# Regrouping of destination tiles for the layer-1 edge sums, with a third held stretch per trip from tile 30 on

A Trainium2 kernel in raw Bass, reviewed for correctness before it was run.

## The reference

~~~python
import numpy as np
import jax
import jax.numpy as jnp
def _softmax(x, axis=-1):
    return jax.nn.softmax(x, axis=axis)
def _gelu(x):
    return jax.nn.gelu(x, approximate=True)
def _silu(x):
    return jax.nn.silu(x)
def _sigmoid(x):
    return jax.nn.sigmoid(x)
def _layernorm(x, axis=-1, eps=1e-05):
    m = jnp.mean(x, axis=axis, keepdims=True)
    v = jnp.var(x, axis=axis, keepdims=True)
    return (x - m) / jnp.sqrt(v + eps)
def _scatter_add(tgt, idx, src, axis=0):
    return tgt.at[idx].add(src)
def _segment_sum(src, seg, n):
    return jax.ops.segment_sum(src, seg, n)
kernel_name = 'mk_gnn_resnorm_d2_gnn_r8_638852'
def setup_inputs(seed: int=0):
    np.random.seed(seed)
    _w = jnp.asarray
    def _rec_inputs():
        import jax
        import jax.numpy as jnp
        _gk = jax.random.key(seed)
        x = -0.000202 + 1 * jax.random.normal(jax.random.fold_in(_gk, 1), (6250, 128), jnp.float32)
        src = jax.random.randint(jax.random.fold_in(_gk, 2), (200000,), 0, 6250, jnp.int32)
        dst = jax.random.randint(jax.random.fold_in(_gk, 3), (200000,), 0, 6250, jnp.int32)
        _o = jnp.argsort(dst, stable=True)
        src = src[_o]
        dst = dst[_o]
        edge_type_200 = jax.random.randint(jax.random.fold_in(_gk, 13), (200000,), 0, 200, jnp.int32)
        return (x, src, dst, edge_type_200)
    x, src, dst, edge_type_200 = _rec_inputs()
    def _L0_gnn_setup():
        import jax, jax.numpy as jnp
        import numpy as np
        N, E, D, R = (6250, 100000, 128, 200)
        key = jax.random.key(seed)
        ks = jax.random.split(key, 8)
        h = jax.random.normal(ks[0], (N, D), jnp.float32)
        emb_rel = jax.random.normal(ks[1], (R, D), jnp.float32)
        loop_weight = jax.random.normal(ks[2], (D, D), jnp.float32) * 0.05
        attn_fc_w = jax.random.normal(ks[3], (D, 3 * D), jnp.float32) * 0.05
        attn_fc2_w = jax.random.normal(ks[4], (1, D), jnp.float32) * 0.05
        src = jax.random.randint(ks[5], (E,), 0, N)
        dst = jax.random.randint(ks[6], (E,), 0, N)
        etype = jax.random.randint(ks[7], (E,), 0, R)
        return {'h': h, 'emb_rel': emb_rel, 'loop_weight': loop_weight, 'attn_fc_w': attn_fc_w, 'attn_fc2_w': attn_fc2_w, 'src': src, 'dst': dst, 'etype': etype}
    _L0_gnn_all = _L0_gnn_setup()
    _L0_gnn_in = {k: v for k, v in _L0_gnn_all.items() if k in ('emb_rel', 'loop_weight', 'attn_fc_w', 'attn_fc2_w')}
    del _L0_gnn_all
    def _L1_gnn_setup():
        import jax, jax.numpy as jnp
        import numpy as np
        N_NODES = 12500
        N_EDGES = 80000
        N_RELS = 200
        D = 128
        RRELU_SLOPE = (1.0 / 8.0 + 1.0 / 3.0) / 2.0
        def rrelu(x):
            return jnp.where(x >= 0, x, x * RRELU_SLOPE)
        def _layer(h, e_h, src, dst, iso_mask, norm, W_r, W_sl, W_el):
            self_msg = jnp.where(iso_mask[:, None], h @ W_el, h @ W_sl)
            msg = (e_h + h[src]) @ W_r
            agg = jax.ops.segment_sum(msg, dst, num_segments=h.shape[0])
            return rrelu(agg * norm + self_msg)
        key = jax.random.key(seed)
        ks = jax.random.split(key, 12)
        inp = {'ent_embed': jax.random.normal(ks[0], (N_NODES, D), dtype=jnp.float32), 'rel_embed': jax.random.normal(ks[1], (N_RELS, D), dtype=jnp.float32), 'norm': jax.random.uniform(ks[2], (N_NODES, 1), dtype=jnp.float32), 'src': jax.random.randint(ks[3], (N_EDGES,), 0, N_NODES), 'dst': jax.random.randint(ks[4], (N_EDGES,), 0, N_NODES), 'rel_id': jax.random.randint(ks[5], (N_EDGES,), 0, N_RELS)}
        scale = 1.0 / np.sqrt(D)
        for i, name in enumerate(['W_r1', 'W_sl1', 'W_el1', 'W_r2', 'W_sl2', 'W_el2']):
            inp[name] = jax.random.uniform(ks[6 + i], (D, D), dtype=jnp.float32, minval=-scale, maxval=scale)
        return inp
    _L1_gnn_all = _L1_gnn_setup()
    _L1_gnn_in = {k: v for k, v in _L1_gnn_all.items() if k in ('rel_embed', 'W_r1', 'W_sl1', 'W_el1', 'W_r2', 'W_sl2', 'W_el2')}
    del _L1_gnn_all
    return {'x': x, 'src': src, 'dst': dst, 'edge_type_200': edge_type_200, 'L0_gnn_emb_rel': _L0_gnn_in['emb_rel'], 'L0_gnn_loop_weight': _L0_gnn_in['loop_weight'], 'L0_gnn_attn_fc_w': _L0_gnn_in['attn_fc_w'], 'L0_gnn_attn_fc2_w': _L0_gnn_in['attn_fc2_w'], 'L1_gnn_rel_embed': _L1_gnn_in['rel_embed'], 'L1_gnn_W_r1': _L1_gnn_in['W_r1'], 'L1_gnn_W_sl1': _L1_gnn_in['W_sl1'], 'L1_gnn_W_el1': _L1_gnn_in['W_el1'], 'L1_gnn_W_r2': _L1_gnn_in['W_r2'], 'L1_gnn_W_sl2': _L1_gnn_in['W_sl2'], 'L1_gnn_W_el2': _L1_gnn_in['W_el2']}
def reference(x, src, dst, edge_type_200, L0_gnn_emb_rel, L0_gnn_loop_weight, L0_gnn_attn_fc_w, L0_gnn_attn_fc2_w, L1_gnn_rel_embed, L1_gnn_W_r1, L1_gnn_W_sl1, L1_gnn_W_el1, L1_gnn_W_r2, L1_gnn_W_sl2, L1_gnn_W_el2):
    import jax
    import jax.numpy as jnp
    def _L0_gnn_ref(h, emb_rel, loop_weight, attn_fc_w, attn_fc2_w, src, dst, etype):
        import jax, jax.numpy as jnp
        import numpy as np
        N, E, D, R = (6250, 100000, 128, 200)
        num_nodes = h.shape[0]
        Ws, Wd, Wr = jnp.split(attn_fc_w, 3, axis=1)
        hs = h[src]
        a = hs @ Ws.T + h[dst] @ Wd.T + emb_rel[etype] @ Wr.T
        e = jax.nn.leaky_relu((a @ attn_fc2_w.T)[:, 0], 0.01)
        m = jax.ops.segment_max(e, dst, num_segments=num_nodes)
        w = jnp.exp(e - m[dst])
        denom = jax.ops.segment_sum(w, dst, num_segments=num_nodes)
        alpha = w / denom[dst]
        agg = jax.ops.segment_sum(alpha[:, None] * hs, dst, num_segments=num_nodes)
        deg = jax.ops.segment_sum(jnp.ones_like(e), dst, num_segments=num_nodes)
        agg = jnp.where(deg[:, None] > 0, agg, h)
        return agg + h @ loop_weight
    def _L1_gnn_ref(ent_embed, rel_embed, norm, src, dst, rel_id, W_r1, W_sl1, W_el1, W_r2, W_sl2, W_el2):
        import jax, jax.numpy as jnp
        import numpy as np
        N_NODES = 12500
        N_EDGES = 80000
        N_RELS = 200
        D = 128
        RRELU_SLOPE = (1.0 / 8.0 + 1.0 / 3.0) / 2.0
        def rrelu(x):
            return jnp.where(x >= 0, x, x * RRELU_SLOPE)
        def _layer(h, e_h, src, dst, iso_mask, norm, W_r, W_sl, W_el):
            self_msg = jnp.where(iso_mask[:, None], h @ W_el, h @ W_sl)
            msg = (e_h + h[src]) @ W_r
            agg = jax.ops.segment_sum(msg, dst, num_segments=h.shape[0])
            return rrelu(agg * norm + self_msg)
        num_nodes = ent_embed.shape[0]
        e_h = rel_embed[rel_id]
        in_deg = jax.ops.segment_sum(jnp.ones_like(dst), dst, num_segments=num_nodes)
        iso_mask = in_deg == 0
        h = ent_embed
        for W_r, W_sl, W_el in [(W_r1, W_sl1, W_el1), (W_r2, W_sl2, W_el2)]:
            h = _layer(h, e_h, src, dst, iso_mask, norm, W_r, W_sl, W_el)
        return h
    deg = jnp.maximum(jax.ops.segment_sum(jnp.ones(dst.shape, jnp.float32), dst, num_segments=6250), 1.0)
    deg_isqrt = deg ** (-0.5)
    x = _layernorm(x + _L0_gnn_ref(x, L0_gnn_emb_rel, L0_gnn_loop_weight, L0_gnn_attn_fc_w, L0_gnn_attn_fc2_w, src, dst, edge_type_200), axis=-1)
    x = _layernorm(x + _L1_gnn_ref(x, L1_gnn_rel_embed, deg_isqrt[:, None], src, dst, edge_type_200, L1_gnn_W_r1, L1_gnn_W_sl1, L1_gnn_W_el1, L1_gnn_W_r2, L1_gnn_W_sl2, L1_gnn_W_el2), axis=-1)
    return x
_drawn_inputs = setup_inputs
def setup_inputs(seed=0):
    import zlib
    import numpy as np
    out = dict(_drawn_inputs(seed))
    spreads = {}
    factors = {}
    for name, (base, spread) in spreads.items():
        noise = np.random.default_rng([zlib.crc32(name.encode()), seed]).standard_normal(out[name].shape)
        drawn = base * np.exp(spread * noise) if base else spread * noise
        out[name] = jnp.asarray(drawn.astype(out[name].dtype))
    for name, factor in factors.items():
        out[name] = (out[name] * factor).astype(out[name].dtype)
    return out
~~~

## The kernel before

This version passed the check below.

Parts that the change does not touch are left out, as marked.

~~~python
from contextlib import ExitStack, contextmanager
import concourse.bass as bass
from concourse import mybir
F32 = mybir.dt.float32
BF16 = mybir.dt.bfloat16
I32 = mybir.dt.int32
I16 = mybir.dt.int16
ALU = mybir.AluOpType
ACT = mybir.ActivationFunctionType
AX = mybir.AxisListType.X
P = 128
N, D, R, E = 6250, 128, 200, 200000
R2 = R - P
TN = 125
NT = N // TN
PAIRS = NT // 2
C = 33
HC = C // 2
WIN = C * P
GRAN = 32
EP = 125
EW = E // EP
NS = EW // GRAN
HW = 132
CUTS = ((0, 112), (112, EP))
G = 5
KG = N // G
TG = TN // G
GC = 2
GW = GC * P // GRAN
GB = 128
NGB = -(-KG // GB)
KGP = NGB * GB
HI = NT
CW = G * HI
GROUPS = (4, 4, 4, 4, 3, 3, 3)
JB = max(GROUPS)
BT = len(GROUPS)
GROUP_AT = [sum(GROUPS[:j_]) for j_ in range(BT)]
BCH = JB * GC
HGR = 32
NHG = KGP // HGR
HNODES = HGR * G
XP = 25
NXP = NT // XP
QB = 4
QK = 4
QW = WIN // (QB * QK)
WMG = 3
NWM = C // WMG
ACC_AT = (0, 9, 19, C - 1)
NAC = len(ACC_AT)
BIG = 1e30
SHIFT = 128.0
TO_WHOLE = 12582912.0
NBK = 2
RD = 4
HS = HI + 2
HH = HS // 2
RD_WORDS = HH * TN
ND3 = 3 * D
SLOPE = (1.0 / 8.0 + 1.0 / 3.0) / 2.0
EPS = 1e-5
NBMAX = -(-E // WIN)
PADW = -(-(NBMAX * WIN) // P) - E // P + 1
PAD = P * PADW
NODST = 16383.0
GRP = 4
NG = -(-C // GRP)
TGRP = 8
NTG = -(-C // TGRP)
L0_LINKS = 37
GT = 4
NGR = -(-NT // GT)
HOTS = 26
NU = 4
SLEN = 3 * NU
STRETCH, DONE_U = {}, [0] * NGR
for t_ in range(6, NT):
    for k_ in range(2):
        best = None
        for g_ in range(NGR - 1):
            n_ = min(SLEN, t_ + 1 + k_ - DONE_U[g_])
            if GT * g_ + GT + 1 <= t_ and n_ >= 2 and STRETCH.get((t_, 0), (NGR,))[0] != g_ and (best is None or n_ > best[0]):
                best = (n_, g_)
        if best is not None:
            n_, g_ = best
            STRETCH[t_, k_] = (g_, DONE_U[g_], DONE_U[g_] + n_)
            DONE_U[g_] += n_
STRETCHES = list(STRETCH)
HELD, HELD_AT, HELD_TO = [], {}, {}
for key_ in STRETCHES:
    g_, u_, e_ = STRETCH[key_]
    for i_ in range(-(-(e_ - u_) // NU)):
        HELD_AT[key_ + (i_,)] = len(HELD)
        HELD.append((key_, g_, u_ + i_ * NU, min(u_ + i_ * NU + NU, e_)))
    HELD_TO[key_] = len(HELD)
def tiles_of(g):
    return range(GT * g, min(GT * g + GT, NT))
PIECES, GROUP_TO = [], []
for g_ in range(NGR):
    each_ = RD_WORDS // (TN * len(tiles_of(g_)))
    for u_ in range(DONE_U[g_], HS, each_):
        PIECES.append((0, g_, u_, min(u_ + each_, HS)))
    GROUP_TO.append(len(PIECES))
LOWER = len(PIECES)
for t_ in range(NT):
    PIECES += [(1, t_, 0, HH), (1, t_, HH, HS)]
assert EP * EW == E and NS * GRAN == EW and NT * TN == N and KG * G == N and TG * G == TN and sum(GROUPS) == TG and JB <= 4
assert QB * QK * QW == WIN and QW % C == 0 and CW <= 256 and NXP * XP == NT and NBMAX * WIN <= E + PAD
SEQ = {}
for k_ in range(QK):
    SEQ["dr", 0, k_] = len(SEQ)
SEQ["types", 0] = len(SEQ)
SEQ["turned", 0] = len(SEQ)
for t_ in range(NT):
    if t_ + 1 < NT:
        for k_ in range(QK):
            SEQ["dr", t_ + 1, k_] = len(SEQ)
    if t_ == 0:
        SEQ["types", 1] = len(SEQ)
        SEQ["turned", 1] = len(SEQ)
        for b_ in range(NGB):
            SEQ["idx", b_] = len(SEQ)
    for j_ in range(BT):
        SEQ["cnt", t_, j_] = len(SEQ)
        if 1 <= t_ < NT - 1 and j_ == 2:
            SEQ["types", t_ + 1] = len(SEQ)
        if 1 <= t_ < NT - 1 and j_ == 3:
            SEQ["turned", t_ + 1] = len(SEQ)
    SEQ["node", t_] = len(SEQ)
class Chain:
    def __init__(self, eng, sem, passed):
# ... lines 134 to 149 left out
def build(nc, x, src, dst, etype, emb_rel, loop_w, fc_w, fc2_w, rel_emb, W_r, W_sl, W_el, out):
    ctx = ExitStack()
    with ctx:
        def sb(name, shape, dt=F32):
            return ctx.enter_context(nc.sbuf_tensor(name, shape, dt))
        def sem(name):
            return ctx.enter_context(nc.semaphore(name))
        def dram(name, shape, dt):
            return nc.dram_tensor(name, shape, dt, kind="Internal").ap()
# ... lines 159 to 167 left out
        AW = 46928
# ... lines 169 to 189 left out
        ROWS_AT = at_[0]
        rows = carve([P, 2, C, HW])
        TOH_AT = at_[0]
        toh = carve([P, C, R], BF16)
        HOTB_AT = at_[0]
# ... lines 195 to 199 left out
        LIST_AT = at_[0]
# ... lines 201 to 204 left out
        AT_AT = at_[0]
        AT = carve([P, HI, TN], BF16)
        OHM_AT = at_[0]
# ... lines 208 to 228 left out
        IDX_AT = 16000 - 2 * KGP
        SRC_AT = at_[0]
        srcl = carve([P, EW], I32)
        REC_AT = at_[0]
# ... lines 233 to 294 left out
        FS = sb("FS", [P, C])
        LS = sb("LS", [P, C])
# ... lines 297 to 302 left out
        M = sb("M", [P, C])
# ... lines 304 to 307 left out
        XY = sb("XY", [1, 2, P])
# ... lines 309 to 342 left out
        bank01 = [ctx.enter_context(nc.psum_tensor(f"bank{i}", [P, 512], F32)) for i in range(2)]
        pair = [ctx.enter_context(nc.psum_tensor(f"pair{i}", [P, 1024], F32)) for i in range(NBK)]
        bank67 = [ctx.enter_context(nc.psum_tensor(f"bank{i}", [P, 512], F32)) for i in (6, 7)]
# ... lines 346 to 351 left out
        S = {}
# ... lines 353 to 356 left out
        def s(name):
            if name not in S:
                S[name] = s(spare.pop()) if name.startswith("g_") else sem(name)
            return S[name]
        def seq(*key):
            return SEQ[key]
        def slot(n):
            return bank[2 + 2 * (n % NBK)]
        def node_bank(t):
            return bank[(2, 3, 0)[t % 3]]
        def half(n):
# ... lines 368 to 370 left out
        def groups_of(n, w):
# ... lines 372 to 374 left out
            return two[:, 0:2 * CW].rearrange("p (d h) -> p h d", h=HI), two[:, 512:512 + CW].rearrange("p (d h) -> p h d", h=HI)
        def per_tile(flat, n):
            return flat.rearrange("p (t d) -> p t d", t=n)
        block = ctx.enter_context(nc.Block())
# ... lines 379 to 413 left out
        ROWS_STORED = 16 * 2 * NXP
        def sp_fast(sp):
            def load_sources(t, first):
                sp.dma_start(srcw[:, t % 2, :], src[bass.ds(first, WIN)].rearrange("(p c) -> p c", c=C)).then_inc(s("ld_s%d" % (t % 2)), 16)
            def window(t):
                return sp.value_load(plan_i[0:1, t:t + 1], min_val=0, max_val=E - WIN)
            def load_lists(t, first):
                if t >= 2:
# ... lines 422 to 432 left out
            def reshape_terms(t):
                sp.wait_ge(s("ev"), seq("dr", t, QK - 1) + 1)
                for b in range(QB):
                    sp.dma_start(drs[t % 2, :, b * QK * QW:(b + 1) * QK * QW], drow[GRAN * b:GRAN * b + 3].rearrange("p k w -> p (k w)"))\
# ... lines 437 to 441 left out
            def store_counts(t):
                sp.wait_ge(s("ev"), seq("cnt", t, BT - 1) + 1)
                if t + 2 < NT:
                    sp.wait_ge(s("wm"), NWM * (t + 1) + 1)
                sp.dma_start(counts[t][:, 2 * TN:HS * TN], AT[:, :, :].rearrange("p h d -> p (h d)")).then_inc(s("at_stored"), 16)
                sp.wait_ge(s("ev"), seq("turned", t) + 1)
                sp.dma_start(counts[t][:, 0:2 * TN], ctb[:, t % 2, :, :].rearrange("p h d -> p (h d)")).then_inc(s("at_stored"), 16)
            def store_x1(t):
                sp.wait_ge(s("x1_ready"), t + 1)
                sp.dma_start(x1d[t * TN:(t + 1) * TN], yr[0:TN, t % 2, :]).then_inc(s("x1_stored"), 16)
            def load_held(t, k, i):
                if (t, k, i) not in HELD_AT:
                    return
                n = HELD_AT[t, k, i]
                key, g, u0, u1 = HELD[n]
                if n >= 2:
                    sp.wait_ge(s("held_done"), n - 1)
                sp.wait_ge(s("at_stored"), 32 * GT * (g + 1))
                sp.dma_start(held[:, n % 2, 0:GT * (u1 - u0) * TN].rearrange("p (t f) -> p t f", t=GT),
                             counts[GT * g:GT * g + GT, :, u0 * TN:u1 * TN].rearrange("t p f -> p t f")).then_inc(s("held%d" % (n % 2)), 16)
            def load_piece(m):
                k, j, u0, u1 = PIECES[m]
                tiles = tiles_of(j) if k == 0 else range(j, j + 1)
                sp.wait_ge(s("at_stored"), 32 * (tiles[-1] + 1))
                if m >= RD:
                    sp.wait_ge(s("piece_done"), m - RD + 1)
                sp.dma_start(ring[:, m % RD, 0:len(tiles) * (u1 - u0) * TN].rearrange("p (t f) -> p t f", t=len(tiles)),
                             counts[tiles[0]:tiles[-1] + 1, :, u0 * TN:u1 * TN].rearrange("t p f -> p t f"))\
                    .then_inc(s("ring%d" % (m % RD)), 16)
            f1 = window(1)
            load_sources(1, f1)
            f0 = window(0)
            sp.wait_ge(s("st_l16"), 64)
            load_wide(0, f0)
            load_lists(0, f0)
# ... lines 477 to 484 left out
            for t in range(NT):
                if t + 2 < NT:
                    f2 = window(t + 2)
                    load_lists(t + 2, f2)
                load_held(t, 0, 1)
                load_held(t, 0, 2)
                if t + 2 < NT:
                    load_wide(t + 2, f2)
                if t + 1 < NT:
                    reshape_terms(t + 1)
                else:
                    for m in range(RD):
                        load_piece(m)
                load_held(t, 1, 0)
                load_held(t, 1, 1)
                if t < NT - 1:
                    store_x1(t)
                load_held(t, 1, 2)
                load_held(t + 1, 0, 0)
                store_counts(t)
            store_x1(NT - 1)
            for m in range(RD, len(PIECES)):
                load_piece(m)
        def pool_shared(pool):
            pool.iota(iota_i[:], [[1, 256]], base=0, channel_multiplier=0).then_inc(s("iotas"), 1)
            pool.iota(thr_i[:], [[TN, NT + 1]], base=0, channel_multiplier=0).then_inc(s("iotas"), 1)
            pool.iota(kcol_i[:], [[CW * GB, NGB]], base=0, channel_multiplier=CW).then_inc(s("iotas"), 1)
            pool.iota(pcol_i[:], [[0, 1]], base=0, channel_multiplier=1).then_inc(s("iotas"), 1)
            pool.memset(ident[:], 0.0).then_inc(s("pool_c"), 1)
            pool.memset(tri[:], 0.0).then_inc(s("pool_c"), 1)
            pool.wait_ge(s("pool_c"), 1)
            pool.affine_select(out=ident[:], in_=ident[:], compare_op=ALU.not_equal, fill=1.0, base=0,
                               pattern=[[-1, P]], channel_multiplier=1).then_inc(s("consts"), 1)
            pool.wait_ge(s("pool_c"), 2)
# ... lines 519 to 559 left out
        def act_evac(act, n, o, i):
            act.wait_ge(s("pb"), n + 1)
            act.activation(o, i, ACT.Copy).then_inc(s("ev"), 1)
        def act_fast(act):
            def terms(t):
# ... lines 565 to 572 left out
            def types(t):
# ... lines 574 to 576 left out
                if t >= 2:
                    act.wait_ge(s("at_stored"), 32 * (t - 1))
                    act.wait_ge(s("acc_c"), NAC * (t - 1))
                act.activation(ctb[:, t % 2, 0, :], b_[:, 0:TN], ACT.Copy)
                act.activation(ctb[0:R2, t % 2, 1, :], b_[0:R2, P:P + TN], ACT.Copy).then_inc(s("ev"), 1)
            def batch(t, j):
                if j == 0 and t >= 1:
                    act.wait_ge(s("at_stored"), 32 * t)
                n = seq("cnt", t, j)
                d0, w = GROUP_AT[j] * G, GROUPS[j]
                if w == 4:
                    act_evac(act, n, AT[:, :, d0:d0 + w * G].rearrange("p h (b d) -> p h b d", b=2), groups_of(n, w))
                else:
                    two, one = groups_of(n, w)
                    act.wait_ge(s("pb"), n + 1)
                    act.activation(AT[:, :, d0:d0 + 2 * G], two, ACT.Copy)
                    act.activation(AT[:, :, d0 + 2 * G:d0 + 3 * G], one, ACT.Copy).then_inc(s("ev"), 1)
            def self_in(t):
                act.wait_ge(s("xT"), t + 1)
# ... lines 596 to 603 left out
            def node_a(k, t):
                n = k * NT + t
                b_ = half(seq("node", t)) if k == 0 else node_bank(t)
                act.wait_ge(s("nm"), n + 1)
                if k == 0:
                    act.activation(hs0[0:TN, t, 0:D], b_[0:TN, 2 * D:ND3], ACT.Copy).then_inc(s("h0"), 1)
                else:
                    act.activation(hs1[0:TN, t, 0:D], b_[0:TN, 2 * D:ND3], ACT.Copy, scale=norm[0:TN, t:t + 1]).then_inc(s("h0"), 1)
                if n >= 2:
                    act.wait_ge(s("res_set"), n - 1)
# ... lines 614 to 619 left out
            def own_turned(t):
                n = seq("node", t)
                act.wait_ge(s("pb"), n + 1)
                act.activation(acc[:, t, 0:TN], slot(n)[:, P:P + TN], ACT.Copy).then_inc(s("ev"), 1)
            def load_x1(t):
                if t >= 3:
# ... lines 626 to 695 left out
            for j in range(4):
                act.wait_ge(s("out%d" % j), 16 * len(range(j, NT, 4)))
        def pe_shared(pe):
            pe.wait_ge(s("ld_att"), 16 * 5)
            pe.matmul(bank[0][:, 0:ND3], w2[:, 0:1].broadcast_to([P, P]), wfc[:], start=True, stop=True).then_inc(s("vb_ps"), 1)
            pe.matmul(bank[1][:, 0:1], wfc[:, D:2 * D], w2[:, 0:1], start=True, stop=True).then_inc(s("vd_ps"), 1)
            pe.wait_ge(s("hist_ready"), 1)
# ... lines 703 to 710 left out
        def pe_fast(pe):
# ... lines 712 to 721 left out
            def before(n):
                if n >= NBK:
                    pe.wait_ge(s("ev"), n - NBK + 1)
                return slot(n)
            def terms(t):
# ... lines 727 to 744 left out
            def types(t):
                n = seq("turned", t)
                b_ = before(n)
                pe.wait_ge(s("ev"), seq("types", t) + 1)
                pe.matmul(b_[:, 0:TN], ctd[0:TN, 0:P], identb[0:TN, 0:TN], start=True, stop=True)
                pe.matmul(b_[0:R2, P:P + TN], ctd[0:TN, P:R], identb[0:TN, 0:TN], start=True, stop=True).then_inc(s("pb"), 1)
            def degree(t):
                pe.wait_ge(s("ev"), seq("turned", t) + 1)
                o = sums[0:TN, D + 2:D + 3]
                pe.matmul(o, ctb[:, t % 2, 0, :], onesb[:, 0:1], start=True, stop=False)
                pe.matmul(o, ctb[0:R2, t % 2, 1, :], onesb[0:R2, 0:1], start=False, stop=True)
            def batch(t, j):
                pe.wait_ge(s("oh"), BT * t + j + 1)
                sl = (BT * t + j) % 2
                n = seq("cnt", t, j)
                before(n)
# ... lines 761 to 764 left out
                r.then_inc(s("pb"), 1)
            def unit(o, moving, u, start, stop):
                for j in range(3):
                    js = slice(j * D, (j + 1) * D)
                    if u < 2:
                        n_ = (P, R2)[u]
                        w = relW[0:n_, 0, u, js]
                    else:
                        n_ = TN
                        w = hs0[0:TN, u - 2, js]
                    r = pe.matmul(o, w, moving[0:n_], start=start and j == 0, stop=stop and j == 2)
                return r
            def stretch(t, k, i):
                if (t, k, i) not in HELD_AT:
                    return
                n = HELD_AT[t, k, i]
                key, g, u0, u1 = HELD[n]
                m = STRETCHES.index(key)
                if i == 0 and m >= 1:
                    pe.wait_ge(s("st_read"), m)
                if u1 > 2:
                    pe.wait_ge(s("hs_ready"), u1 - 2)
                pe.wait_ge(s("held%d" % (n % 2)), 16 * (n // 2 + 1))
                part = held[:, n % 2, 0:GT * (u1 - u0) * TN].rearrange("p (t u d) -> p t u d", t=GT, d=TN)
                for u in range(u0, u1):
                    r = unit(per_tile(bank[6][:, 0:GT * TN], GT), part[:, :, u - u0, :], u, u == STRETCH[key][1], u == STRETCH[key][2] - 1)
                r.then_inc(s("held_done"), 1)
            def x1_in(t):
                pe.wait_ge(s("x1_ready"), t + 1)
                b_ = before(seq("node", t))
                pe.transpose(b_[:, 0:TN], yr[0:TN, t % 2, :], ident[0:TN, 0:TN]).then_inc(s("hT"), 1)
            def x1_node(t):
                pe.wait_ge(s("hTc"), t + 1)
                pe.matmul(half(seq("node", t))[0:TN, 0:ND3], nT[:, 1, 0:TN], wall[:, 0, :], start=True, stop=True).then_inc(s("nm"), 1)
            def own_turned(t):
                pe.wait_ge(s("res_set"), t + 1)
                pe.transpose(slot(seq("node", t))[:, P:P + TN], agg2[0:TN, t % 2, :], ident[0:TN, 0:TN]).then_inc(s("pb"), 1)
            pe.transpose(bank[2][:, 0:P], relr[:, 0, :], ident[:])
            pe.transpose(bank[2][:, P:R], relr[0:R2, 1, :], ident[0:R2, 0:R2]).then_inc(s("relT_ps"), 1)
            self_in(0)
            self_out(0)
            pe.wait_ge(s("relT_c"), 1)
            for k in range(2):
                pe.matmul(bank[4 + k][:, 0:D], relT[:, 0:P], wall[:, k, 2 * D:ND3], start=True, stop=True)
                pe.matmul(bank[4 + k][0:R2, D:2 * D], relT[:, P:R], wall[:, k, 2 * D:ND3], start=True, stop=True).then_inc(s("relW_ps"), 1)
            pe.wait_ge(s("relW_used"), 1)
            terms(0)
            types_in(0)
            types(0)
            for t in range(NT):
# ... lines 815 to 826 left out
                pe.matmul(bank[0][:, 2 * P + 1:2 * P + 2], cfb[0:1, 1, :], ones[0:1, 0:1], start=True, stop=True).then_inc(s("cf_ps"), 1)
                stretch(t, 0, 0)
                if t >= 1:
                    pe.wait_ge(s("fin"), t)
# ... lines 831 to 838 left out
                if t + 1 < NT:
                    terms(t + 1)
                stretch(t, 0, 1)
                if t == 0:
                    types_in(1)
                    types(1)
                    for b in range(NGB):
# ... lines 846 to 849 left out
                            r = pe.transpose(b_[:, m * P:(m + 1) * P], recc[:, b % 2, m // GC, (m % GC) * P:(m % GC + 1) * P], ident[:])
                        r.then_inc(s("pb"), 1)
                    for j in range(BT):
                        batch(0, j)
                else:
                    batch(t, 0)
                    stretch(t, 0, 2)
                    for j in range(1, 3):
                        batch(t, j)
                    if t + 1 < NT:
                        types_in(t + 1)
                    batch(t, 3)
                    if t + 1 < NT:
                        types(t + 1)
                    stretch(t, 1, 0)
                    for j in range(4, BT):
                        batch(t, j)
                x1_in(t)
                stretch(t, 1, 1)
                x1_node(t)
                stretch(t, 1, 2)
            def node_m(t):
                n = NT + t
                if t % GT == 0:
                    pe.wait_ge(s("h_ready"), t // GT + 1)
                if t >= 3:
                    pe.wait_ge(s("r1"), n - 2)
                    pe.wait_ge(s("h0"), 2 * (n - 2))
                pe.matmul(node_bank(t)[0:TN, 0:ND3], hb[:, t // GT % 2, t % GT * TN:t % GT * TN + TN], wall[:, 1, :], start=True, stop=True)\
                    .then_inc(s("nm"), 1)
            pe.wait_ge(s("self_used"), NT)
            pe.wait_ge(s("st_read"), len(STRETCHES))
            owed = []
            for m in range(LOWER):
                k, g, u0, u1 = PIECES[m]
                w = len(tiles_of(g))
                o = per_tile(bank[(1, 6)[g % 2]][:, 0:w * TN], w)
                if u0 == DONE_U[g] and g >= 2:
                    pe.wait_ge(s("sum_read"), g - 1)
                pe.wait_ge(s("ring%d" % (m % RD)), 16 * (m // RD + 1))
                part = ring[:, m % RD, 0:w * (u1 - u0) * TN].rearrange("p (t u d) -> p t u d", t=w, d=TN)
                for u in range(u0, u1):
                    if u == HS - 1 and g == 0:
                        pe.wait_ge(s("hs_ready"), NT)
                    r = unit(o, part[:, :, u - u0, :], u, u == DONE_U[g], u == HS - 1)
                    if u >= DONE_U[g] + 2 and owed and u < u1 - 1:
                        node_m(owed.pop(0))
                r.then_inc(s("piece_done"), 1)
                if u1 == HS:
                    if g == 0:
                        own_turned(NT - 1)
                        pe.wait_ge(s("ev"), len(SEQ))
                    for t in owed:
                        node_m(t)
                    owed = list(tiles_of(g))
            AMID = {6 + 4 * j_: t_ for j_, t_ in enumerate(tiles_of(NGR - 1))}
            for m in range(LOWER, len(PIECES)):
                k, t, u0, u1 = PIECES[m]
                o = bank[4 + t % 2][0:TN, 0:ND3]
                if u0 == 0 and t >= 2:
                    pe.wait_ge(s("sum_read"), NGR + t - 1)
                pe.wait_ge(s("ring%d" % (m % RD)), 16 * (m // RD + 1))
                part = ring[:, m % RD, 0:(u1 - u0) * TN].rearrange("p (u d) -> p u d", d=TN)
                for u in range(u0, u1):
                    if t == 0 and u in AMID:
                        node_m(AMID[u])
                    if t == 0 and u >= 2:
                        pe.wait_ge(s("hs_ready"), NT + u - 1)
                    if u < 2:
                        n_ = (P, R2)[u]
                        r = pe.matmul(o, part[0:n_, u, :], relW[0:n_, 1, u, :], start=(u == 0), stop=False)
                    else:
                        r = pe.matmul(o, part[0:TN, u - u0, :], hs1[0:TN, u - 2, :], start=False, stop=(u == HS - 1))
# ... lines 923 to 1012 left out
        def dve_fast(v, link):
# ... lines 1014 to 1061 left out
            def paired(hot_, col2, n_):
                w = hot_.shape[-1]
                shape = [P, n_, w // 2, 2]
                return v.tensor_tensor(hot_.rearrange("p c (j t) -> p c j t", t=2),
                                       iotap[:, 0:w].rearrange("p (j t) -> p j t", t=2)[:, None, :, :].broadcast_to(shape),
                                       col2[:, :, None, :].broadcast_to(shape), ALU.is_equal)
# ... lines 1068 to 1074 left out
                    v.wait_ge(s("wm"), NWM * t)
                    v.wait_ge(s("acc_c"), NAC * t)
                    v.wait_ge(s("pb"), seq("types", t - 1) + 1)
                paired(hotb, dl2, C)
                paired(toh, et2, C).then_inc(s("hot_ready"), 1)
                v.tensor_tensor(Kx[:, 1:C], dstB[:, 1:C], dstB[:, 0:C - 1], ALU.subtract)
                v.tensor_scalar(FS[:], dstB[:], dstB[:, 0:1], None, ALU.subtract)
                link(v.tensor_scalar(LS[:], dstB[:], dstB[:, C - 1:C], -1.0, ALU.subtract, ALU.mult))
            def terms(t):
                v.wait_ge(s("ld_dr"), 16 * (t + 1))
                link(v.tensor_tensor(dr[:], drw[:, 0, :], drw[:, 1, :], ALU.add))
                v.tensor_tensor(dr[:], dr[:], drw[:, 2, :], ALU.add).then_inc(s("dr_summed"), 1)
            def weights(t):
                q = t % 2
                if t >= 1:
                    stretch_sum(t - 1, 1)
                v.wait_ge(s("dr_summed"), t + 1)
                if t == 0:
                    v.wait_ge(s("gath_x"), 16 * C)
                else:
                    v.wait_ge(s("gath%d" % q), 16 * C * (t // 2 + q))
                v.tensor_tensor(u[:], rows[:, q, :, D], dr[:], ALU.add).then_inc(s("u_done"), 1)
                v.wait_ge(s("u_done"), t + 1)
                link(v.tensor_tensor_scan(lf[:], Kx[:, 0:C], u[:], 0.0, ALU.add, ALU.max))
                v.tensor_tensor_scan(lm_in[:, ::-1], Kx[:, C:0:-1], lf[:, ::-1], 0.0, ALU.add, ALU.max).then_inc(s("th_ready"), 1)
                v.scalar_tensor_tensor(le[:], u[:], 0.01, u[:], ALU.mult, ALU.max)
                if t >= 1:
                    node_in(0, t - 1)
                v.wait_ge(s("th_ps"), t + 1)
                v.tensor_tensor_scan(XY[0:1, 0, :], full[0:1, 0, :], bank[0][0:1, 0:P], 0.0, ALU.add, ALU.max)
                link(v.tensor_tensor_scan(XY[0:1, 1, ::-1], full[0:1, 1, ::-1], bank[0][0:1, P:2 * P][:, ::-1], 0.0, ALU.add, ALU.max))
# ... lines 1106 to 1137 left out
            def node_in(k, t):
                n = k * NT + t
                b_ = half(seq("node", t)) if k == 0 else node_bank(t)
                o = agg2[0:TN, t % 2, :] if k == 0 else acc[0:TN, t, :]
                v.wait_ge(s("nm"), n + 1)
                v.wait_ge(s("h0"), 2 * n + 2)
                if k == 0 and t >= 2:
                    v.wait_ge(s("pb"), seq("node", t - 2) + 1)
                v.scalar_tensor_tensor(o, b_[0:TN, 0:D], iso[0:TN, t:t + 1], slt[0:TN, n % 2, :], ALU.mult, ALU.add)\
                    .then_inc(s("res_set"), 1)
                if n >= 2:
                    v.wait_ge(s("hs_ready"), n - 1)
                r_, hi = b_[0:TN, 2 * D:ND3], hs[k][0:TN, t, 0:D]
                if k == 0:
                    v.tensor_tensor(tmp[0:TN, n % 2, :], r_, hi, ALU.subtract).then_inc(s("r1"), 1)
                else:
                    v.scalar_tensor_tensor(tmp[0:TN, n % 2, :], r_, norm[0:TN, t:t + 1], hi, ALU.mult, ALU.subtract).then_inc(s("r1"), 1)
            def node_out(k, t):
                n = k * NT + t
                v.wait_ge(s("h1"), n + 1)
                v.tensor_tensor(hs[k][0:TN, t, 2 * D:ND3], tmp[0:TN, n % 2, :], hs[k][0:TN, t, D:2 * D], ALU.subtract)\
                    .then_inc(s("hs_ready"), 1)
            def stretch_sum(t, k):
                if (t, k) not in STRETCH:
                    return
                g = STRETCH[t, k][0]
                m = STRETCHES.index((t, k))
                v.wait_ge(s("held_done"), HELD_TO[t, k])
                v.wait_ge(s("ev"), seq("node", GT * g + GT - 1) + 1)
                if m >= 1:
                    v.wait_ge(s("st_read"), m)
                a = acc[:, GT * g:GT * g + GT, 0:TN]
                v.tensor_tensor(a, per_tile(bank[6][:, 0:GT * TN], GT), a, ALU.add).then_inc(s("st_read"), 1)
            def batch(t, j):
                n = BT * t + j
                if j == 0:
                    for kind in range(2):
                        r = v.tensor_copy(idx2[:, t % 2, kind, :].rearrange("p (g c t) -> p g c t", c=GC, t=2),
                                          idx[:, t * TG:(t + 1) * TG, kind * GC:(kind + 1) * GC][:, :, :, None].broadcast_to([P, TG, GC, 2]))
                    link(r)
                if n >= 2:
                    v.wait_ge(s("pb"), seq("cnt", (n - 2) // BT, (n - 2) % BT) + 1)
                c0, n_ = GROUP_AT[j] * GC * 2, GROUPS[j] * GC
                for kind, o in ((0, ohm), (1, ohl)):
                    r = paired(o[:, n % 2, 0:n_, :], idx2[:, t % 2, kind, c0:c0 + n_ * 2].rearrange("p (c t) -> p c t", t=2), n_)
                r.then_inc(s("oh"), 1)
            def records():
                v.wait_ge(s("st_l16"), 64)
                v.wait_ge(s("ld_src"), 32)
                a, i_ = qf[0:EP], srcl[0:EP]
                link(v.tensor_scalar(a, i_, 1.0 / TN, -0.496, ALU.mult, ALU.add))
                link(v.tensor_scalar(a, a, TO_WHOLE, TO_WHOLE, ALU.add, ALU.subtract))
                v.scalar_tensor_tensor(recs[0:EP, :, GRAN:2 * GRAN], a.rearrange("p (j r) -> p j r", r=GRAN), -float(TN),
                                       i_.rearrange("p (j r) -> p j r", r=GRAN), ALU.mult, ALU.add)
                v.scalar_tensor_tensor(recs[0:EP, :, 0:GRAN], dall[0:EP].rearrange("p (j r) -> p j r", r=GRAN), float(HI),
                                       a.rearrange("p (j r) -> p j r", r=GRAN), ALU.mult, ALU.add).then_inc(s("recs_ready"), 1)
# ... lines 1194 to 1198 left out
            for t in range(NT):
# ... lines 1200 to 1203 left out
                if t == 0:
                    finalize(0)
                    prepare_edges(1)
                    for b in range(NGB):
# ... lines 1208 to 1210 left out
                        for m in range(2):
                            w = recw[:, b, :, m * GRAN:(m + 1) * GRAN]
                            o = recc[:, b % 2, m, :].rearrange("p (j r) -> p j r", r=GRAN)
                            r = v.tensor_scalar(o, w, kcol[:, b:b + 1], None, ALU.subtract) if m == 0 else v.tensor_copy(o, w)
                        r.then_inc(s("recc_ready"), 1)
                    v.wait_ge(s("ev"), seq("idx", NGB - 1) + 1)
                    for j in range(BT):
                        batch(0, j)
                    normalise(0)
                else:
                    for j in range(2):
                        batch(t, j)
                    if more:
                        prepare_edges(t + 1)
                    stretch_sum(t, 0)
                    batch(t, 2)
                    finalize(t)
                    batch(t, 3)
                    normalise(t)
                    for j in range(4, BT):
                        batch(t, j)
                if more:
                    terms(t + 1)
            node_in(0, NT - 1)
            node_out(0, NT - 1)
            stretch_sum(NT - 1, 1)
            v.wait_ge(s("st_read"), len(STRETCHES))
            def finish(g):
                w = len(tiles_of(g))
                o = hb[:, g % 2, 0:w * TN]
                v.wait_ge(s("piece_done"), GROUP_TO[g])
                v.wait_ge(s("ev"), seq("node", tiles_of(g)[-1]) + 1)
                if g >= 2:
                    v.wait_ge(s("nm"), NT + GT * (g - 1))
                v.tensor_tensor(per_tile(o, w), per_tile(bank[(1, 6)[g % 2]][:, 0:w * TN], w), acc[:, GT * g:GT * g + w, 0:TN], ALU.add)\
                    .then_inc(s("sum_read"), 1)
                v.wait_ge(s("sum_read"), g + 1)
                v.scalar_tensor_tensor(o, o, SLOPE, o, ALU.mult, ALU.max).then_inc(s("h_ready"), 1)
            for g in range(NGR + 1):
                if g >= 1:
                    for t in tiles_of(g - 1):
                        node_in(1, t)
                        if t >= 1:
                            node_out(1, t - 1)
                if g < NGR:
                    finish(g)
            node_out(1, NT - 1)
            def layer_sum(t, o):
                b_, n_ = bank[4 + t % 2], norm[0:TN, t:t + 1]
                v.wait_ge(s("piece_done"), LOWER + 2 * t + 2)
                link(v.scalar_tensor_tensor(o, b_[0:TN, 0:D], n_, acc[0:TN, t, :], ALU.mult, ALU.add))
                link(v.scalar_tensor_tensor(o, b_[0:TN, D:2 * D], n_, o, ALU.mult, ALU.add))
                v.scalar_tensor_tensor(o, b_[0:TN, 2 * D:ND3], n_, o, ALU.mult, ALU.add).then_inc(s("sum_read"), 1)
                v.wait_ge(s("sum_read"), NGR + t + 1)
            def normalised(t):
                yt = yo[0:TN, t % 4, :]
# ... lines 1267 to 1318 left out
        g_mrun = carve([P, NT])
        def g_tile(t_, i):
            return t_[:, bass.ds(i, 1), :].rearrange("p a f -> p (a f)")
        def sp_general(sp):
# ... lines 1323 to 1413 left out
        def pe_general(pe):
# ... lines 1415 to 1479 left out
            for k in (1, 2):
# ... lines 1481 to 1488 left out
                with pe.Fori(0, NT) as i:
# ... lines 1490 to 1493 left out
                    pe.sem_clear(s("g_fs"))
                    pe.matmul(bank[6][0:TN, 0:D], g_sT[:, 0:TN], wall[:, k - 1, 2 * D:ND3], start=True, stop=True).then_inc(s("g_fo"), 1)
        def dve_general(v):
            gc = [0]
# ... lines 1498 to 1540 left out
            v.wait_ge(s("g_nd"), NT)
            v.tensor_reduce(g_small[:, 0:1], g_ssd[:, :, 0], AX, ALU.min).then_inc(s("g_low"), 1)
            v.tensor_reduce(g_small[0:1, 3:4], g_rrow[0:1, :], AX, ALU.min)
            v.wait_ge(s("g_low_ps"), 1)
# ... lines 1545 to 1661 left out
            def layer_norm(k):
                v.wait_ge(s("rs"), 2 if k == 0 else 3)
                if k == 0:
                    v.reciprocal(norm[0:TN], norm[0:TN])
                link(v.reciprocal(rstd[0:TN], rstd[0:TN]))
                turn_over()
                with v.Fori(0, NT) as i:
                    one = bass.ds(i, 1)
                    a = g_acc[0:TN, one, 0:D].rearrange("p a f -> p (a f)")
                    v.tensor_scalar(a, a, mv[0:TN, one, 0:1].rearrange("p a f -> p (a f)"), rstd[0:TN, one],
                                    ALU.subtract, ALU.mult).then_inc(s("g_ns1") if k == 0 else s("g_fin"), 1)
            layer_norm(0)
            v.wait_ge(s("g_ns1"), NT)
# ... lines 1675 to 1786 left out
_INS = ['x', 'src', 'dst', 'edge_type_200', 'L0_gnn_emb_rel', 'L0_gnn_loop_weight', 'L0_gnn_attn_fc_w', 'L0_gnn_attn_fc2_w',
        'L1_gnn_rel_embed', 'L1_gnn_W_r1', 'L1_gnn_W_sl1', 'L1_gnn_W_el1', 'L1_gnn_W_r2', 'L1_gnn_W_sl2', 'L1_gnn_W_el2']
def kernel(**inputs):
# ... lines 1790 to 1795 left out
    for name in _INS:
        v = _np.ascontiguousarray(inputs[name])
        arrays[f"in_{name}_dram"] = v
        a[name] = nc.dram_tensor(f"in_{name}_dram", v.shape, _mybir.dt.from_np(v.dtype), kind="ExternalInput").ap()
    out = nc.dram_tensor("out_0_dram", (N, D), F32, kind="ExternalOutput").ap()
# ... lines 1801 to 1807 left out
~~~

## The change

The change moves more of the second layer's neighbour-sum matmuls into the main tile loop, where the tensor engine has gaps, so that less is left for the tail. Groups of destination tiles get variable sizes (eleven of four, then three of two). This lets the last tiles become eligible early, and a two-tile group carries twice as many units per held load. From tile 30 on each trip runs up to three stretches instead of two: the second one is interleaved between count batches, and the third sits after the x1 transpose, around `x1_node(t)`. Every `GT * g` index and count is replaced by the prefix table `GAT`.

~~~diff
--- before.py
+++ after.py
@@ -70,34 +70,42 @@
 TGRP = 8
 NTG = -(-C // TGRP)
 L0_LINKS = 37
 GT = 4
-NGR = -(-NT // GT)
+GSIZES = (4,) * 11 + (2,) * 3
+GAT = [sum(GSIZES[:g_]) for g_ in range(len(GSIZES) + 1)]
+NGR = len(GSIZES)
+GROUP_OF = [g_ for g_ in range(NGR) for _ in range(GSIZES[g_])]
 HOTS = 26
 NU = 4
-SLEN = 3 * NU
+THIRD = 30
+SLENS = (3 * NU, 3 * NU, 2 * NU)
 STRETCH, DONE_U = {}, [0] * NGR
 for t_ in range(6, NT):
-    for k_ in range(2):
+    for k_ in range(3 if t_ >= THIRD else 2):
         best = None
         for g_ in range(NGR - 1):
-            n_ = min(SLEN, t_ + 1 + k_ - DONE_U[g_])
-            if GT * g_ + GT + 1 <= t_ and n_ >= 2 and STRETCH.get((t_, 0), (NGR,))[0] != g_ and (best is None or n_ > best[0]):
+            w_ = GSIZES[g_]
+            n_ = min(SLENS[k_] * GT // w_, t_ + (1, 1 if t_ >= THIRD else 2, 2)[k_] - DONE_U[g_])
+            if GAT[g_ + 1] + (k_ == 0) <= t_ and n_ * w_ >= 2 * GT and STRETCH.get((t_, k_ - 1), (NGR,))[0] != g_ \
+                    and (best is None or n_ * w_ > best[0] * GSIZES[best[1]]):
                 best = (n_, g_)
-        if best is not None:
-            n_, g_ = best
-            STRETCH[t_, k_] = (g_, DONE_U[g_], DONE_U[g_] + n_)
-            DONE_U[g_] += n_
+        if best is None:
+            break
+        n_, g_ = best
+        STRETCH[t_, k_] = (g_, DONE_U[g_], DONE_U[g_] + n_)
+        DONE_U[g_] += n_
 STRETCHES = list(STRETCH)
 HELD, HELD_AT, HELD_TO = [], {}, {}
 for key_ in STRETCHES:
     g_, u_, e_ = STRETCH[key_]
-    for i_ in range(-(-(e_ - u_) // NU)):
+    nu_ = NU * GT // GSIZES[g_]
+    for i_ in range(-(-(e_ - u_) // nu_)):
         HELD_AT[key_ + (i_,)] = len(HELD)
-        HELD.append((key_, g_, u_ + i_ * NU, min(u_ + i_ * NU + NU, e_)))
+        HELD.append((key_, g_, u_ + i_ * nu_, min(u_ + i_ * nu_ + nu_, e_)))
     HELD_TO[key_] = len(HELD)
 def tiles_of(g):
-    return range(GT * g, min(GT * g + GT, NT))
+    return range(GAT[g], GAT[g + 1])
 PIECES, GROUP_TO = [], []
 for g_ in range(NGR):
     each_ = RD_WORDS // (TN * len(tiles_of(g_)))
     for u_ in range(DONE_U[g_], HS, each_):
@@ -455,11 +463,12 @@
                 n = HELD_AT[t, k, i]
                 key, g, u0, u1 = HELD[n]
                 if n >= 2:
                     sp.wait_ge(s("held_done"), n - 1)
-                sp.wait_ge(s("at_stored"), 32 * GT * (g + 1))
-                sp.dma_start(held[:, n % 2, 0:GT * (u1 - u0) * TN].rearrange("p (t f) -> p t f", t=GT),
-                             counts[GT * g:GT * g + GT, :, u0 * TN:u1 * TN].rearrange("t p f -> p t f")).then_inc(s("held%d" % (n % 2)), 16)
+                w = GSIZES[g]
+                sp.wait_ge(s("at_stored"), 32 * GAT[g + 1])
+                sp.dma_start(held[:, n % 2, 0:w * (u1 - u0) * TN].rearrange("p (t f) -> p t f", t=w),
+                             counts[GAT[g]:GAT[g + 1], :, u0 * TN:u1 * TN].rearrange("t p f -> p t f")).then_inc(s("held%d" % (n % 2)), 16)
             def load_piece(m):
                 k, j, u0, u1 = PIECES[m]
                 tiles = tiles_of(j) if k == 0 else range(j, j + 1)
                 sp.wait_ge(s("at_stored"), 32 * (tiles[-1] + 1))
@@ -499,8 +508,10 @@
                 load_held(t, 1, 1)
                 if t < NT - 1:
                     store_x1(t)
                 load_held(t, 1, 2)
+                load_held(t, 2, 0)
+                load_held(t, 2, 1)
                 load_held(t + 1, 0, 0)
                 store_counts(t)
             store_x1(NT - 1)
             for m in range(RD, len(PIECES)):
@@ -784,11 +795,12 @@
                     pe.wait_ge(s("st_read"), m)
                 if u1 > 2:
                     pe.wait_ge(s("hs_ready"), u1 - 2)
                 pe.wait_ge(s("held%d" % (n % 2)), 16 * (n // 2 + 1))
-                part = held[:, n % 2, 0:GT * (u1 - u0) * TN].rearrange("p (t u d) -> p t u d", t=GT, d=TN)
+                w = GSIZES[g]
+                part = held[:, n % 2, 0:w * (u1 - u0) * TN].rearrange("p (t u d) -> p t u d", t=w, d=TN)
                 for u in range(u0, u1):
-                    r = unit(per_tile(bank[6][:, 0:GT * TN], GT), part[:, :, u - u0, :], u, u == STRETCH[key][1], u == STRETCH[key][2] - 1)
+                    r = unit(per_tile(bank[6][:, 0:w * TN], w), part[:, :, u - u0, :], u, u == STRETCH[key][1], u == STRETCH[key][2] - 1)
                 r.then_inc(s("held_done"), 1)
             def x1_in(t):
                 pe.wait_ge(s("x1_ready"), t + 1)
                 b_ = before(seq("node", t))
@@ -861,22 +873,34 @@
                     batch(t, 3)
                     if t + 1 < NT:
                         types(t + 1)
                     stretch(t, 1, 0)
-                    for j in range(4, BT):
-                        batch(t, j)
+                    batch(t, 4)
+                    if (t, 2) in STRETCH:
+                        stretch(t, 1, 1)
+                    batch(t, 5)
+                    if (t, 2) in STRETCH:
+                        stretch(t, 1, 2)
+                    batch(t, 6)
                 x1_in(t)
-                stretch(t, 1, 1)
+                if (t, 2) in STRETCH:
+                    stretch(t, 2, 0)
+                else:
+                    stretch(t, 1, 1)
                 x1_node(t)
-                stretch(t, 1, 2)
+                if (t, 2) in STRETCH:
+                    stretch(t, 2, 1)
+                else:
+                    stretch(t, 1, 2)
             def node_m(t):
                 n = NT + t
-                if t % GT == 0:
-                    pe.wait_ge(s("h_ready"), t // GT + 1)
+                g = GROUP_OF[t]
+                if t == GAT[g]:
+                    pe.wait_ge(s("h_ready"), g + 1)
                 if t >= 3:
                     pe.wait_ge(s("r1"), n - 2)
                     pe.wait_ge(s("h0"), 2 * (n - 2))
-                pe.matmul(node_bank(t)[0:TN, 0:ND3], hb[:, t // GT % 2, t % GT * TN:t % GT * TN + TN], wall[:, 1, :], start=True, stop=True)\
+                pe.matmul(node_bank(t)[0:TN, 0:ND3], hb[:, g % 2, (t - GAT[g]) * TN:(t - GAT[g] + 1) * TN], wall[:, 1, :], start=True, stop=True)\
                     .then_inc(s("nm"), 1)
             pe.wait_ge(s("self_used"), NT)
             pe.wait_ge(s("st_read"), len(STRETCHES))
             owed = []
@@ -1086,9 +1110,9 @@
                 v.tensor_tensor(dr[:], dr[:], drw[:, 2, :], ALU.add).then_inc(s("dr_summed"), 1)
             def weights(t):
                 q = t % 2
                 if t >= 1:
-                    stretch_sum(t - 1, 1)
+                    stretch_sum(t - 1, 2 if (t - 1, 2) in STRETCH else 1)
                 v.wait_ge(s("dr_summed"), t + 1)
                 if t == 0:
                     v.wait_ge(s("gath_x"), 16 * C)
                 else:
@@ -1162,13 +1186,14 @@
                     return
                 g = STRETCH[t, k][0]
                 m = STRETCHES.index((t, k))
                 v.wait_ge(s("held_done"), HELD_TO[t, k])
-                v.wait_ge(s("ev"), seq("node", GT * g + GT - 1) + 1)
+                w = GSIZES[g]
+                v.wait_ge(s("ev"), seq("node", GAT[g + 1] - 1) + 1)
                 if m >= 1:
                     v.wait_ge(s("st_read"), m)
-                a = acc[:, GT * g:GT * g + GT, 0:TN]
-                v.tensor_tensor(a, per_tile(bank[6][:, 0:GT * TN], GT), a, ALU.add).then_inc(s("st_read"), 1)
+                a = acc[:, GAT[g]:GAT[g + 1], 0:TN]
+                v.tensor_tensor(a, per_tile(bank[6][:, 0:w * TN], w), a, ALU.add).then_inc(s("st_read"), 1)
             def batch(t, j):
                 n = BT * t + j
                 if j == 0:
                     for kind in range(2):
@@ -1228,22 +1253,24 @@
                     batch(t, 3)
                     normalise(t)
                     for j in range(4, BT):
                         batch(t, j)
+                    if (t, 2) in STRETCH:
+                        stretch_sum(t, 1)
                 if more:
                     terms(t + 1)
             node_in(0, NT - 1)
             node_out(0, NT - 1)
-            stretch_sum(NT - 1, 1)
+            stretch_sum(NT - 1, 2 if (NT - 1, 2) in STRETCH else 1)
             v.wait_ge(s("st_read"), len(STRETCHES))
             def finish(g):
                 w = len(tiles_of(g))
                 o = hb[:, g % 2, 0:w * TN]
                 v.wait_ge(s("piece_done"), GROUP_TO[g])
                 v.wait_ge(s("ev"), seq("node", tiles_of(g)[-1]) + 1)
                 if g >= 2:
-                    v.wait_ge(s("nm"), NT + GT * (g - 1))
-                v.tensor_tensor(per_tile(o, w), per_tile(bank[(1, 6)[g % 2]][:, 0:w * TN], w), acc[:, GT * g:GT * g + w, 0:TN], ALU.add)\
+                    v.wait_ge(s("nm"), NT + GAT[g - 1])
+                v.tensor_tensor(per_tile(o, w), per_tile(bank[(1, 6)[g % 2]][:, 0:w * TN], w), acc[:, GAT[g]:GAT[g + 1], 0:TN], ALU.add)\
                     .then_inc(s("sum_read"), 1)
                 v.wait_ge(s("sum_read"), g + 1)
                 v.scalar_tensor_tensor(o, o, SLOPE, o, ALU.mult, ALU.max).then_inc(s("h_ready"), 1)
             for g in range(NGR + 1):
~~~

## The check

The check is the build for the chip, then a run in the instruction-level simulator with its race detector on. The run must end, and the outputs must be finite and agree with the reference within bounds. The ways it can end:

A. it passes
B. a data race: two accesses to the same memory (SBUF, PSUM or DRAM) that nothing orders, a PSUM bank conflict among them
C. a semaphore race: a wait that different increments can meet, or an increment or clear that is not ordered with a wait and can change what the wait sees
D. deadlock or hang: instructions wait on each other for ever, whether the build finds the cycle, the simulator stops, or the run times out
E. NaN or inf turns up in an output or on the way
F. wrong values: finite, but they differ from the reference by more than the check allows
G. a read of memory that was never written or still holds another tile's data, or an access out of bounds
H. the build refuses the kernel: no space, an operand or instruction that the hardware rules do not allow, or a check of the builder such as low-precision accumulation
I. the chip stops the program with an error

## The review, before the run

**Schedule tables.** `GAT` is 0, 4, …, 44, 46, 48, 50 and `NGR` is 14. Walking the greedy loop by hand, every trip from 30 to 49 gets stretches 0, 1 and 2. The last trip gets (12, 24..48), (8, 44..50) and (10, 44..51). The largest `DONE_U` is 51, below `HS` = 52, so every group keeps a piece with `u1 == HS`. `LOWER` is 19. The four pieces preloaded at t = 49 belong to groups 0 to 3, which are stored by then.

**Buffer sizes.** A held item is 4·4·125 or 2·8·125 words, both 2000. A ring piece is at most 2·13·125 = 3250 = `RD_WORDS`. A stretch needs at most 3, 3 and 2 items, and the load and stretch calls cover exactly those.

**held.** HELD order is (t,0,·), (t,1,·), (t,2,·). SP issues and PE consumes in that order, in both branches of `if (t, 2) in STRETCH`. Reuse is ordered by `sp.wait_ge(s("held_done"), n - 1)`, and arrival by a semaphore per slot. Safe.

**counts in DRAM.** Stretches 1 and 2 may now take a group that ends at tile t-1. Their load waits `32 * GAT[g + 1]` ≤ 32t, and `store_counts(t-1)` precedes it on SP. `load_held(t + 1, 0, 0)` comes before `store_counts(t)`, but stretch 0 still requires `GAT[g+1] + 1 <= t`, so it also needs at most 32t. ACT's `at_stored` wait in `batch` limits stores in flight to one tile, so partial increments cannot satisfy an earlier wait.

**Bank 6 and acc.** A new stretch waits `st_read >= m`. DVE sums (t,0) mid-trip, (t,1) after batch 6, and (t,2) in `weights(t+1)` or after the loop, which matches `STRETCHES` order. Stretch 2 may repeat stretch 0's group, as at t = 33; the `st_read` wait orders the update of `acc`. The newest tile summed is t-1. Its `ev` count comes from `own_turned(t-1)`, which the SEQ order places before the dr entries of trip t.

**hs0.** From trip 30 on the limits are t+1 for stretches 0 and 1 and t+2 for stretch 2 (before that, stretch 1 has t+2), so PE waits `hs_ready` at t-1 or t. Stretch 1 already needed t before the change. Group 0's tail reads unit 50 without its own wait. However, stretch (49,2) ends at 51 and waits for 49. The final `st_read` also comes after `node_out(0, NT - 1)` on DVE.

**Tail.** Bank (1,6)[g%2] is reused after `sum_read >= g-1`. `finish` overwrites `hb` after `nm >= NT + GAT[g-1]`, exactly the nodes of group g-2. For g = 13, `node_m(46)` at u = 2 needs `h_ready` 13. That needs `finish(12)`, which follows `node_in` of 44 and 45, and their matmuls were issued by the end of group 12. `AMID` still maps units 6 and 10 to tiles 48 and 49, after `finish(13)`. Upper-layer counts use `NGR` consistently.

**Deadlock, the main suspicion.** Before, PE used (t,1,2) after `x1_node`; now it uses it between batches 5 and 6. SP still loads it after `store_x1(t)`, which waits for `x1_ready`. If that increment depended on batch 6, the engines would lock. `normalise(t)` stands before DVE's batch 4, and PE's batch 5 already needs DVE's later one-hots. A DVE increment is therefore safe. The increment itself is in code left out, so this is the place that deserves the least trust.

DVE's new wait in `stretch_sum(t, 1)` comes after all seven one-hot batches, and only `terms(t+1)` follows it, so PE and ACT can reach batch 6. While `t + 2 < NT`, `store_counts(t)` waits for ACT's first scaled one-hots of the next trip (`wm`), but all loads those need are issued earlier on SP.

**Numerics.** Only the order of the partial sums changes. A two-tile group writes 250 columns of one bank, and `start` still falls on the first unit of each stretch. No dtype changes.

Chances: A 82%, B 4%, C 2%, D 7%, E 0.5%, F 2%, G 1%, H 1%, I 0.5%.

Forecast: A.

## The result

The version passed the check. It also gave the right result on a Trainium2 chip.

## Which parts matter

Each of these was run through the same check:

- the change without its part at lines 459 to 503 (from `sp.wait_ge(s("at_stored"), 32 * GT * (g + 1))`) of the kernel before: was refused by the build ("IndexError: slice (Some(0), Some(4000), None) for dimension 2 is out of range [0, 2000] for [128, 2, 2000] /   line 1760, in build: @block.sync /   line 1766, in _: sp_fast(sp)")

## Why

**Item size in `held`.** The part left out decides this one. Without the new `w = GSIZES[g]` on the load side, the build refused a slice to 4000 against 2000 in a `[128, 2, 2000]` tensor. 4000 is 4 · 8 · 125, so it is a two-tile group's eight-unit item sliced as if it had four tiles. With `w` the item is 2 · 8 · 125 = 2000, the same as 4 · 4 · 125, and it fits exactly. The run also shows that two-tile groups do enter the held schedule. It stopped at the first bad slice, so it does not judge the rest of that part.

**The store count.** `sp.wait_ge(s("at_stored"), 32 * GAT[g + 1])` asks for every tile up to the last of the group. For group 12 that is 32 · 48 = 1536. The old form would give 32 · 4 · 13 = 1664, more than the 1600 that 50 tiles ever post (not run).

**Loads issued ahead of the store.** SP issues `load_held(t + 1, 0, 0)` before `store_counts(t)`. The term `+ (k_ == 0)` keeps that load at 32t or less, and `store_counts(t-1)` precedes it on SP. Without the term, the greedy choice for (8, 0) would be group 1. SP in trip 7 would then wait for 256 while the store that takes the count past 224 stands behind it (not run).

**Order of the held items.** HELD numbers (t,2,·) before (t+1,0,·). SP's two new calls stand in that order, and PE consumes in that order in both branches. If `load_held(t + 1, 0, 0)` came first, its `held_done` wait could need the first item of (t,2), whose load would be behind it. That happens where stretch 2 has two items, as at t = 33, units 24 to 32 of group 7 (not run).

**Bank 6 and `acc`.** Every stretch but the first opens only after `pe.wait_ge(s("st_read"), m)`, and each stretch needs its own sum on DVE. Where trip t has a stretch 2, stretch 1's sum moved into trip t, after all seven one-hot batches. PE finishes (t,1,2) between batches 5 and 6, so the one-hots that PE needs to reach that item are already produced. Had the sum stood before DVE's batch 5, DVE would wait for (t,1,2) while PE, at batch 5 and ahead of that item, waited for DVE's one-hots (not run). Leaving the sum out would leave `st_read` one short for stretch 2 (not run).

**Item (t,1,2) and `x1_ready`.** SP loads it after `store_x1(t)`, and PE now uses it before batch 6. Counting the tables through trip 32 gives (32,1) twelve units of group 7, so a third item exists there. The pass therefore shows that `x1_ready` reached 33 without PE's batch 6 of that trip. The lines that post it are left out, so which engine's work does so is not settled.

**Source units.** The limits t+1 and t+2 hold `u1 - 2` to at most t, and PE waits for that many `hs_ready`. The highest limit is 51 at t = 49, below `HS` = 52. So each group still has a tail piece that ends at `HS`, on which `u1 == HS` and `u == HS - 1` rely.

**Tail indexing.** `if t == GAT[g]` makes tile 46 wait for `h_ready` 13 and read `hb` slot 0 at offset 0. The old formulas give no wait there, slot 1 and offset 250 (not run).

Apart from the item size, these orderings come from reading the code. The pass agrees with them but does not isolate each one.

## On a chip

The version did give the right result on a Trainium2 chip, but one run shows one set of timings. The Trainium skill's page "DMA: Bandwidth & Descriptors" warns that two in-flight DMAs sharing a semaphore can meet a wait early. The code answers this with a `held` semaphore per slot, and with ACT's `at_stored` wait before the next tile's counts are written.

## The review in hindsight

The forecast was right. The size line "A held item is 4·4·125 or 2·8·125 words, both 2000" is what the refused build confirms, down to the 2000-word slot.

The step that decided it was the deadlock paragraph. It set SP's load of (t,1,2), behind `store_x1(t)`, against PE's new place for it before batch 6, and then put DVE's new sum after the last one-hot batch.

That paragraph has one soft spot. "A DVE increment is therefore safe" is conditional, because the increment is in code left out, and the review said so. It could have gone one step further and counted whether a late trip has a third item at all. Trip 32 does, through twelve units of group 7, so the risk was real and not empty.

## What to carry to other kernels

When a fixed group size becomes a table, rework every product of the old constant: buffer slices on both the load side and the use side, semaphore thresholds, slot parity and offsets. Compute each at every group of the new size, not just the first: here the old `hb` slot and offset still hold for tiles 44 and 45 and go wrong at 46. A single unconverted side doubled a slice and the build refused it. When work moves earlier in one engine's stream, list where its load and its consumer stand on the other engines, and check that none of them waits behind the new position.
